# A change to a kernel

A Trainium2 kernel in Tile for eight cores. Each change is traced through the code before it is run; then its result is given, and at the end why.

## The inputs

From the reference program:

~~~python
kernel_name = 'mk_decoder_preln_d1_seqx_r8_3c7f6a'
~~~

The reference program's inputs, by name, type and shape, before any split over the cores:

~~~text
x: bfloat16 [64, 128, 128]
ctx_1024: bfloat16 [64, 77, 128]
L0_attn_Wq: bfloat16 [128, 128]
L0_attn_bq: bfloat16 [128]
L0_attn_Wk: bfloat16 [128, 128]
L0_attn_bk: bfloat16 [128]
L0_attn_Wv: bfloat16 [128, 128]
L0_attn_bv: bfloat16 [128]
L0_attn_Wo: bfloat16 [128, 128]
L0_attn_bo: bfloat16 [128]
L0_xattn_Wq: bfloat16 [16, 128, 8]
L0_xattn_bq: bfloat16 [16, 8]
L0_xattn_Wk: bfloat16 [16, 128, 8]
L0_xattn_bk: bfloat16 [16, 8]
L0_xattn_Wv: bfloat16 [16, 128, 8]
L0_xattn_bv: bfloat16 [16, 8]
L0_xattn_Wo: bfloat16 [128, 128]
L0_xattn_bo: bfloat16 [128]
L0_ffn_router_w: bfloat16 [128, 8]
L0_ffn_up_w: bfloat16 [7, 128, 512]
L0_ffn_gate_w: bfloat16 [7, 128, 512]
L0_ffn_down_w: bfloat16 [7, 512, 128]
L0_ffn_shared_up_w: bfloat16 [128, 512]
L0_ffn_shared_gate_w: bfloat16 [128, 512]
L0_ffn_shared_down_w: bfloat16 [512, 128]
~~~

## The kernel

This version passes the check below.

~~~python
import numpy as np
import ml_dtypes
import concourse.bass as bass
from concourse import mybir
from concourse.libnrt import get_dma_mask_from_physical, logical_to_physical_core_id, PhysicalAddress
BF = mybir.dt.bfloat16
F32 = mybir.dt.float32
ACT = mybir.ActivationFunctionType
OP = mybir.AluOpType
AX = mybir.AxisListType
PSUM = bass.MemoryType.PSUM
ALL = ("core_a", "core_b", "hbm")
NB, S, D, H, DH, T = 8, 128, 128, 16, 8, 77
NE, HID = 8, 512
SCALE = DH ** -0.5
def input_shard_spec():
    return {"x": (ALL, None, None), "ctx_1024": (ALL, None, None)}
def _consts():
    p = np.arange(128)
    d = p % 8
    ident = np.eye(128, dtype=np.float32)
    rot_t = np.zeros((128, 128), np.float32)
    for e in range(128):
        if e % 8 < 4:
            rot_t[e + 4, e] = -1.0
        else:
            rot_t[e - 4, e] = 1.0
    ones_m = np.zeros((128, 4, 32), np.float32)
    for j in range(4):
        ones_m[:, j, 8 * j:8 * j + 8] = 1.0
    ones_row = np.ones((128, 256), np.float32)
    cb = np.concatenate([ident, rot_t, ones_m.reshape(128, 128), ones_row], 1).astype(ml_dtypes.bfloat16)
    inv = 1.0 / 10000.0 ** ((d % 4).astype(np.float32) / 4.0)
    ang = inv[:, None].astype(np.float32) * np.arange(128, dtype=np.float32)[None, :]
    hm = np.stack([(p % 32) // 8 == j for j in range(4)], 1).astype(np.float32)
    cf = np.concatenate([np.cos(ang), np.sin(ang), hm], 1).astype(np.float32)
    return cb, cf
def kernel(tc, ins, outs):
    nc = tc.nc
    out = outs[0]
    cb_np, cf_np = _consts()
    cb_d = nc.inline_tensor(cb_np, name="cst_b")
    cf_d = nc.inline_tensor(cf_np, name="cst_f")
    from contextlib import ExitStack
    with ExitStack() as es:
        cp = es.enter_context(tc.tile_pool(name="const", bufs=1))
        wk = es.enter_context(tc.tile_pool(name="work", bufs=2))
        x_sb = cp.tile([128, NB, D], BF, name="x_sb")
        xr = ins["x"][:, :, :].rearrange("b s d -> s b d")
        cb = cp.tile([128, 640], BF, name="cb")
        cf = cp.tile([128, 260], F32, name="cf")
        wq = cp.tile([128, 4, 128], BF, name="wq")
        brow = cp.tile([1, 8, 128], BF, name="brow")
        ctx_sb = cp.tile([T, NB, D], BF, name="ctx_sb")
        xw = cp.tile([128, 4, 128], BF, name="xw")
        rw = cp.tile([128, NE], BF, name="rw")
        upw = cp.tile([128, NE, HID], BF, name="upw")
        gtw = cp.tile([128, NE, HID], BF, name="gtw")
        dnw = cp.tile([128, NE, 4, D], BF, name="dnw")
        def row(eng, i, ap):
            eng.dma_start(brow[:, i], ap.rearrange("(o d) -> o d", o=1))
        nc.sync.dma_start(x_sb[:, 0:2], xr[:, 0:2])
        nc.scalar.dma_start(cb[:], cb_d[:, :])
        nc.sync.dma_start(wq[:, 0], ins["L0_attn_Wq"][:, :])
        nc.scalar.dma_start(x_sb[:, 2:8], xr[:, 2:8])
        nc.sync.dma_start(wq[:, 1], ins["L0_attn_Wk"][:, :])
        nc.scalar.preload_act_table_set("natural_log_exp_and_others")
        nc.scalar.dma_start(ctx_sb[:], ins["ctx_1024"][:, :, :].rearrange("b s d -> s b d"))
        row(nc.sync, 0, ins["L0_attn_bq"][:])
        row(nc.sync, 1, ins["L0_attn_bk"][:])
        nc.sync.dma_start(cf[:], cf_d[:, :])
        row(nc.sync, 5, ins["L0_xattn_bk"][:, :].rearrange("h k -> (h k)"))
        nc.sync.dma_start(wq[:, 2], ins["L0_attn_Wv"][:, :])
        nc.sync.dma_start(wq[:, 3], ins["L0_attn_Wo"][:, :])
        row(nc.sync, 2, ins["L0_attn_bv"][:])
        row(nc.sync, 3, ins["L0_attn_bo"][:])
        for i, n in enumerate(["Wk", "Wv", "Wq"]):
            nc.gpsimd.dma_start(xw[:, (i + 1) % 3].rearrange("d (h k) -> d h k", h=H), ins["L0_xattn_" + n][:, :, :].rearrange("h d k -> d h k"))
        for i, n in ((4, "bq"), (6, "bv")):
            row(nc.sync, i, ins["L0_xattn_" + n][:, :].rearrange("h k -> (h k)"))
        row(nc.sync, 7, ins["L0_xattn_bo"][:])
        nc.sync.dma_start(xw[:, 3], ins["L0_xattn_Wo"][:, :])
        nc.sync.dma_start(rw[:], ins["L0_ffn_router_w"][:, :])
        nc.sync.dma_start(gtw[:, 7], ins["L0_ffn_shared_gate_w"][:, :])
        nc.sync.dma_start(upw[:, 7], ins["L0_ffn_shared_up_w"][:, :])
        nc.sync.dma_start(dnw[:, 7], ins["L0_ffn_shared_down_w"][:, :].rearrange("(c h) d -> h c d", h=128))
        nc.sync.dma_start(gtw[:, 0:7], ins["L0_ffn_gate_w"][:, :, :].rearrange("e d h -> d e h"))
        nc.sync.dma_start(upw[:, 0:7], ins["L0_ffn_up_w"][:, :, :].rearrange("e d h -> d e h"))
        for e in range(7):
            nc.sync.dma_start(dnw[:, e], ins["L0_ffn_down_w"][e, :, :].rearrange("(c h) d -> h c d", h=128))
        ident, rot2, ones_r = cb[:, 0:128], cb[:, 0:256], cb[:, 384:512]
        rot_t = cb[:, 128:256]
        csT, hm = cf[:, 0:256].rearrange("p (z s) -> p z s", z=2), cf[:, 256:260]
        ones256 = cb[:, 384:640]
        wT = cp.tile([128, 6, 128], BF, name="wT")
        bcol = cp.tile([128, 8], F32, name="bcol")
        bcb = cp.tile([128, 6], BF, name="bcb")
        crow = cp.tile([128, 2, 128], BF, name="crow")
        rrow = cp.tile([128, 4, 128], BF, name="rrow")
        nc.vector.memset(crow[:], 0.0)
        nc.vector.memset(rrow[:], 0.0)
        x1 = cp.tile([128, NB, D], F32, name="x1")
        x2 = cp.tile([128, NB, D], F32, name="x2")
        yT = cp.tile([128, 3, NB * S], BF, name="yT")
        vm = cp.tile([128, NB, H, 9], BF, name="vm")
        kT = cp.tile([128, NB * S], BF, name="kT")
        qbd = cp.tile([128, 2, 4, NB * S], BF, name="qbd")
        ctxT = cp.tile([128, NB * T], BF, name="ctxT")
        kxT = cp.tile([128, NB * T], BF, name="kxT")
        vx = cp.tile([T, NB, H, 9], BF, name="vx")
        warm = cp.tile([128, 128], BF, name="warm")
        nc.vector.memset(warm[:], 0.0)
        eps = cp.tile([128, 1], F32, name="eps")
        nc.vector.memset(eps[:], 1e-5)
        nc.vector.memset(vm[:, :, :, 8:9], 1.0)
        nc.vector.memset(vx[:, :, :, 8:9], 1.0)
        stage = cp.tile([128, 8, NB * D], BF, name="stage")
        with tc.tile_pool(name="pt", bufs=2, space=PSUM) as pt, tc.tile_pool(name="spool", bufs=2, space=PSUM) as spool, \
                tc.tile_pool(name="opool", bufs=1, space=PSUM) as opool, tc.tile_pool(name="fpool", bufs=1, space=PSUM) as fpool, tc.tile_pool(name="ppool", bufs=8) as ppool:
            one11 = cb[0:1, 384:385]
            def bias_cols(ps, lo, idx):
                for i, bi in enumerate(idx):
                    nc.tensor.matmul(ps[:, lo + i:lo + i + 1], brow[:, bi], one11, start=True, stop=True)
            def wprep_qk():
                wps = pt.tile([128, 512], F32, name="wps", tag="pt")
                nc.tensor.matmul(wps[:, 0:256], wq[:, 0], rot2, start=True, stop=True)
                nc.tensor.matmul(wps[:, 256:512], wq[:, 1], rot2, start=True, stop=True)
                bps = pt.tile([128, 512], F32, name="bps", tag="pt")
                bias_cols(bps, 0, [0, 1])
                fill(6)
                nc.vector.tensor_copy(bcb[:, 0:2], bps[:, 0:2])
                nc.vector.tensor_copy(wT[:, 0:4].rearrange("p a b -> p (a b)"), wps[:])
                for w in range(2):
                    nc.tensor.matmul(bps[0:1, 128 + 128 * w:256 + 128 * w], bcb[:, w:w + 1], rot_t, start=True, stop=True)
                nc.scalar.copy(rrow[0:1, 2:4].rearrange("p a b -> p (a b)"), brow[:, 0:2].rearrange("p a b -> p (a b)"))
                nc.scalar.copy(rrow[0:1, 0:2].rearrange("p a b -> p (a b)"), bps[0:1, 128:384])
            fpt = fpool.tile([128, 512], F32, name="fp")
            wtile = fpt[:, 384:512]
            def fill(n):
                for i in range(n):
                    nc.tensor.matmul(wtile, warm[:], warm[:], start=True, stop=True)
            def wprep_vo():
                wps = pt.tile([128, 512], F32, name="wps2", tag="pt")
                nc.tensor.matmul(wps[:, 0:128], wq[:, 2], ident, start=True, stop=True)
                nc.tensor.matmul(wps[:, 128:256], wq[:, 3], ident, start=True, stop=True)
                nc.scalar.copy(wT[:, 4:6].rearrange("p a b -> p (a b)"), wps[:, 0:256])
            def wprep_x():
                bps = pt.tile([128, 512], F32, name="bps2", tag="pt")
                bias_cols(bps, 0, [4, 2, 6])
                nc.vector.tensor_copy(bcol[:, 4:5], bps[:, 0:1])
                nc.vector.tensor_copy(bcb[:, 4:6], bps[:, 1:3])
                nc.tensor.matmul(bps[0:1, 128:256], bcb[:, 4:5], wT[:, 5], start=True, stop=True)
                nc.tensor.matmul(bps[0:1, 256:384], bcb[:, 5:6], xw[:, 3], start=True, stop=True)
                nc.vector.tensor_tensor(crow[0:1, 0], bps[0:1, 128:256], brow[:, 3], op=OP.add)
                nc.vector.tensor_tensor(crow[0:1, 1], bps[0:1, 256:384], brow[:, 7], op=OP.add)
            def ln_stats(src, ps, fin=True):
                n = 2 * len(ps)
                mv = wk.tile([128, 6, 2], F32, name="mv", bufs=6)
                st = wk.tile([128, 6, 6], F32, name="st", bufs=4)
                for i in range(n):
                    nc.vector.bn_stats(st[:, i], src[:, 2 * ps[0] + i])
                for i in range(n):
                    nc.vector.bn_aggr(mv[:, i], st[:, i])
                rstd = wk.tile([128, 6], F32, name="rstd", bufs=6)
                if fin:
                    ln_rstd(mv, rstd, n)
                return mv, rstd
            def ln_rstd(mv, rstd, n=2):
                lv = wk.tile([128, 6], F32, name="lv", bufs=4)
                nc.scalar.activation(lv[:, 0:n], mv[:, 0:n, 1], ACT.Ln, bias=eps[:])
                nc.scalar.activation(rstd[:, 0:n], lv[:, 0:n], ACT.Exp, scale=-0.5)
            def ln_y(src, p, mv, rstd, o, eng, y=None):
                if y is None:
                    y = wk.tile([128, 2, D], BF, name="y", bufs=4)
                if eng == "pool":
                    nm = wk.tile([128, 2], F32, name="nm", bufs=4)
                    nc.gpsimd.tensor_scalar(nm[:], mv[:, o:o + 2, 0], -1.0, 1.0, op0=OP.mult, op1=OP.mult)
                for i in range(2):
                    if eng == "pool":
                        nc.gpsimd.tensor_scalar(y[:, i], src[:, 2 * p + i], nm[:, i:i + 1], rstd[:, o + i:o + i + 1], op0=OP.add, op1=OP.mult)
                    else:
                        nc.vector.tensor_scalar(y[:, i], src[:, 2 * p + i], mv[:, o + i, 0:1], rstd[:, o + i:o + i + 1], op0=OP.subtract, op1=OP.mult)
                return y
            def ln_tp(y):
                tp = pt.tile([128, 512], BF, name="tp", tag="pt")
                for i in range(2):
                    nc.tensor.transpose(tp[:, i * 128:(i + 1) * 128], y[:, i], ident)
                return tp
            def ln_t(y, p, ph, eng):
                tp = ln_tp(y)
                (nc.scalar.copy if eng == "act" else nc.vector.tensor_copy)(yT[:, ph, p * 256:(p + 1) * 256], tp[:, 0:256])
            def masks(ph, p, qr, npool):
                for j in range(4):
                    qo = qbd[:, ph, j, p * 256:(p + 1) * 256]
                    if j < npool:
                        nc.gpsimd.tensor_scalar(qo, qr[:], hm[:, j:j + 1], 1.0, op0=OP.mult, op1=OP.mult)
                    else:
                        nc.vector.tensor_scalar(qo, qr[:], hm[:, j:j + 1], None, op0=OP.mult)
            def proj(p, w):
                ps = slice(p * 256, (p + 1) * 256)
                qp = pt.tile([128, 2, 256], F32, name="qp", tag="pt")
                for z in range(2):
                    nc.tensor.matmul(qp[:, z], rrow[:, w if z else 2 + w], ones256, start=True, stop=False)
                    nc.tensor.matmul(qp[:, z], wT[:, 2 * w + z], yT[:, 0, ps], start=False, stop=True)
                return qp
            def rope(p, w, qp):
                tt = wk.tile([128, 2, 256], BF, name="tt", bufs=4)
                nc.vector.tensor_tensor(tt[:].rearrange("p z (b s) -> p z b s", b=2), qp[:].rearrange("p z (b s) -> p z b s", b=2),
                                        csT.unsqueeze(2).to_broadcast([128, 2, 2, 128]), op=OP.mult)
                if w == 0:
                    qr = wk.tile([128, 256], BF, name="qr", bufs=3)
                    nc.vector.tensor_tensor(qr[:], tt[:, 0], tt[:, 1], op=OP.add)
                    masks(0, p, qr, 0)
                else:
                    nc.vector.tensor_tensor(kT[:, p * 256:(p + 1) * 256], tt[:, 0], tt[:, 1], op=OP.add)
            def prep_v(p):
                vp = pt.tile([128, 2, 128], F32, name="vp", tag="pt")
                for i in range(2):
                    nc.tensor.matmul(vp[:, i], yT[:, 0, (2 * p + i) * 128:(2 * p + i + 1) * 128], wT[:, 4], start=True, stop=True)
                nc.scalar.copy(vm[:, 2 * p:2 * p + 2, :, 0:8].rearrange("p b h d -> p (b h) d"), vp[:].rearrange("p b (h d) -> p (b h) d", h=H))
            def xproj(p):
                qp = pt.tile([128, 256], F32, name="xqp", tag="pt")
                nc.tensor.matmul(qp[:], xw[:, 0], yT[:, 1, p * 256:(p + 1) * 256], start=True, stop=True)
                qr = wk.tile([128, 256], BF, name="qr", bufs=3)
                nc.vector.tensor_scalar(qr[:], qp[:], bcol[:, 4:5], None, op0=OP.add)
                masks(1, p, qr, 0)
            def ctx_t():
                tp = spool.tile([128, 2, 4, 128], F32, name="sp")
                tb = tp[:].rearrange("p a h q -> p (a h q)").bitcast(BF).rearrange("p (a q) -> p a q", a=2)
                for b in range(NB):
                    nc.tensor.transpose(tb[:, b // 4, (b % 4) * 80:(b % 4) * 80 + T], ctx_sb[:, b], ident[0:T, 0:T])
                for g in range(2):
                    nc.scalar.copy(ctxT[:, g * 4 * T:(g + 1) * 4 * T].rearrange("p (b t) -> p b t", b=4),
                                   tb[:, g, 0:320].rearrange("p (b t) -> p b t", b=4)[:, :, 0:T])
            def ctx_k():
                n4 = 4 * T
                kp = spool.tile([128, 2, 4, 128], F32, name="sp")
                kf = kp[:].rearrange("p a h q -> p a (h q)")
                bias_cols(kf[:, 0], 400, [5])
                nc.scalar.copy(bcol[:, 5:6], kf[:, 0, 400:401])
                for g in range(2):
                    nc.tensor.matmul(kf[:, g, 0:n4], xw[:, 1], ctxT[:, g * n4:(g + 1) * n4], start=True, stop=True)
                nc.scalar.activation(kxT[:].rearrange("p (g n) -> p g n", g=2), kf[:, :, 0:n4], ACT.Identity, bias=bcol[:, 5:6])
            def ctx_v():
                vp = spool.tile([128, 2, 4, 128], F32, name="sp")
                for b in range(NB):
                    nc.tensor.matmul(vp[0:T, b // 4, b % 4], ctxT[:, b * T:(b + 1) * T], xw[:, 2], start=True, stop=True)
                nc.scalar.copy(vx[:, :, :, 0:8].rearrange("p b h d -> p (b h) d"), vp[0:T].rearrange("p g b (h d) -> p (g b h) d", h=H))
            cfg = [(kT, vm, 128, x_sb, x1), (kxT, vx, T, x1, x2)]
            pbs, sps, fps = {}, {}, {}
            def score(t, k):
                ph, p = divmod(t, 4)
                kt, nk = cfg[ph][0], cfg[ph][2]
                b = 2 * p + k // 2
                sp = sps[t, k] = spool.tile([128, 2, 4, 128], F32, name="sp")
                for gg in range(2):
                    g = 2 * (k % 2) + gg
                    nc.tensor.matmul(sp[0:nk, gg], kt[32 * g:32 * g + 32, b * nk:(b + 1) * nk],
                                     qbd[32 * g:32 * g + 32, ph, :, b * 128:(b + 1) * 128], start=True, stop=True)
            def expo(t, k):
                ph, p = divmod(t, 4)
                nk = cfg[ph][2]
                if k % 2 == 0:
                    pbs[t, k // 2] = ppool.tile([128, H, 128], BF, name="pb")
                sp = sps.pop((t, k))
                pq = pbs[t, k // 2][0:nk, 8 * (k % 2):8 * (k % 2) + 8]
                nc.scalar.activation(pq.rearrange("p h q -> p (h q)"), sp[0:nk].rearrange("p a h q -> p (a h q)"), ACT.Exp, scale=SCALE)
                if ph == 0:
                    nc.gpsimd.affine_select(pq, pq, pattern=[[0, 8], [1, 128]], compare_op=OP.is_ge, fill=0.0, base=0, channel_multiplier=-1)
            def av(t, bi):
                ph, p = divmod(t, 4)
                vt, nk = cfg[ph][1:3]
                if bi == 0:
                    fps[t, 0] = opool.tile([128, 2, H, 9], F32, name="ol")
                pb = pbs.pop((t, bi))
                for h in range(H):
                    nc.tensor.matmul(fps[t, 0][:, bi, h], pb[0:nk, h], vt[:, 2 * p + bi, h], start=True, stop=True)
            def norm(t):
                ol = fps.pop((t, 0))
                rl = wk.tile([128, 2, H], F32, name="rl", bufs=3)
                nc.vector.reciprocal(rl[:], ol[:, :, :, 8])
                on = fps[t, 1] = wk.tile([128, 2, H, 8], BF, name="on", bufs=3)
                nc.vector.tensor_tensor(on[:], ol[:, :, :, 0:8], rl[:].unsqueeze(3).to_broadcast([128, 2, H, 8]), op=OP.mult)
            def otr(t):
                on = fps.pop((t, 1))
                fp = fps[t, 2] = fpt
                tp = fp[:, 0:128].bitcast(BF)
                for bi in range(2):
                    nc.tensor.transpose(tp[:, bi * 128:(bi + 1) * 128], on[:, bi].rearrange("p h d -> p (h d)"), ident)
                oT = fps[t, 3] = wk.tile([128, 256], BF, name="oT", bufs=3)
                nc.vector.tensor_copy(oT[:], tp[:, 0:256])
            def wout(t):
                ph, p = divmod(t, 4)
                fp, oT = fps.pop((t, 2)), fps.pop((t, 3))
                wo = wT[:, 5] if ph == 0 else xw[:, 3]
                res, dst = cfg[ph][3:]
                yp = fp[:, 128:384].rearrange("p (b d) -> p b d", b=2)
                for bi in range(2):
                    nc.tensor.matmul(yp[:, bi], ones_r, crow[:, ph], start=True, stop=False)
                    nc.tensor.matmul(yp[:, bi], oT[:, bi * 128:(bi + 1) * 128], wo, start=False, stop=True)
                nc.vector.tensor_tensor(dst[:, 2 * p:2 * p + 2], yp, res[:, 2 * p:2 * p + 2], op=OP.add)
            E_ = mybir.EngineType
            with tc.manual_schedule(engines={E_.PE, E_.Activation, E_.DVE, E_.Pool}):
                fill(34)
                mv0, rs0 = ln_stats(x_sb, [0])
                wprep_qk()
                fill(12)
                y0 = ln_y(x_sb, 0, mv0, rs0, 0, "dve")
                ln_t(y0, 0, 0, "act")
                mv3, rs3 = ln_stats(x_sb, [1, 2, 3])
                fill(4)
                ys = {q: ln_y(x_sb, q, mv3, rs3, 2 * q - 2, "pool") for q in (1, 2, 3)}
                qp = proj(0, 0)
                kp = proj(0, 1)
                rope(0, 0, qp)
                rope(0, 1, kp)
                ctx_t()
                ln_t(ys.pop(1), 1, 0, "act")
                wprep_vo()
                ctx_k()
                prep_v(0)
                fill(4)
                ctx_v()
                prep_v(1)
                score(0, 0)
                wprep_x()
                lnx = {}
                FILL = [4, 3, 3, 2, 0, 0, 0, 0]
                for t in range(8):
                    p = t + 1
                    expo(t, 0)
                    score(t, 1)
                    if p < 4:
                        if p > 1:
                            prep_v(p)
                        qp = proj(p, 0)
                        rope(p, 0, qp)
                    if t > 0:
                        av(t - 1, 0)
                    if 2 <= t < 6:
                        lnx[t - 2] = ln_stats(x1, [t - 2], False)
                    fill(FILL[t])
                    expo(t, 1)
                    score(t, 2)
                    if 2 <= t < 6:
                        ln_rstd(*lnx[t - 2])
                    if p < 4:
                        kp = proj(p, 1)
                        rope(p, 1, kp)
                    if t > 0:
                        av(t - 1, 1)
                        norm(t - 1)
                    if 3 <= t < 7:
                        xproj(t - 3)
                    if 2 <= t < 6:
                        ys[t - 2] = ln_y(x1, t - 2, lnx[t - 2][0], lnx[t - 2][1], 0, "dve" if t == 2 else "pool")
                    fill(FILL[t])
                    expo(t, 2)
                    score(t, 3)
                    if t < 2:
                        tpl = ln_tp(ys.pop(t + 2))
                    fill(FILL[t])
                    if t > 2:
                        otr(t - 1)
                    expo(t, 3)
                    if t < 2:
                        nc.scalar.copy(yT[:, 0, (t + 2) * 256:(t + 3) * 256], tpl[:, 0:256])
                    if t < 7:
                        score(t + 1, 0)
                    if t in (1, 2):
                        otr(t - 1)
                    if t > 0:
                        wout(t - 1)
                    if 2 <= t < 6:
                        ln_t(ys.pop(t - 2), t - 2, 1, "dve")
                    if t >= 4:
                        nc.gpsimd.memset(stage[:, 2 * t - 8:2 * t - 6].rearrange("p r f -> p (r f)").bitcast(F32), 0.0)
                av(7, 0)
                av(7, 1)
                norm(7)
                otr(7)
                wout(7)
            def layernorm(src, p, ph, y):
                mv, rstd = ln_stats(src, [p])
                ln_y(src, p, mv, rstd, 0, "dve", y)
                ln_t(y, p, ph, "dve")
            yx = cp.tile([128, NE, NB * S], BF, name="yx")
            for g in range(2):
                y = wk.tile([128, 4, D], BF, name="y4")
                layernorm(x2, 2 * g, 2, y[:, 0:2])
                layernorm(x2, 2 * g + 1, 2, y[:, 2:4])
                gs = slice(g * 512, (g + 1) * 512)
                lp = pt.tile([128, 4, NE], F32, name="lp", tag="pt")
                for i in range(4):
                    b = g * 4 + i
                    nc.tensor.matmul(lp[:, i], yT[:, 2, b * 128:(b + 1) * 128], rw[:], start=True, stop=True)
                mx = wk.tile([128, 4], F32, name="mx")
                nc.vector.tensor_reduce(mx[:], lp[:], axis=AX.X, op=OP.max)
                lm = wk.tile([128, 4, NE], F32, name="lm")
                nc.vector.tensor_tensor(lm[:], lp[:], mx[:].unsqueeze(2).to_broadcast([128, 4, NE]), op=OP.subtract)
                ex = wk.tile([128, 4, NE], F32, name="ex")
                nc.scalar.activation(ex[:], lm[:], ACT.Exp)
                sm = wk.tile([128, 4], F32, name="sm")
                nc.vector.tensor_reduce(sm[:], ex[:], axis=AX.X, op=OP.add)
                pr = wk.tile([128, 4], F32, name="pr")
                nc.vector.reciprocal(pr[:], sm[:])
                oh = wk.tile([128, 4, NE], F32, name="oh")
                nc.vector.tensor_single_scalar(oh[:], lm[:], 0.0, op=OP.is_ge)
                mk = wk.tile([128, 4, NE], F32, name="mk")
                nc.vector.tensor_tensor(mk[:], oh[:], pr[:].unsqueeze(2).to_broadcast([128, 4, NE]), op=OP.mult)
                for e in range(7):
                    ys = wk.tile([128, 4, D], BF, name="ys")
                    for i in range(4):
                        nc.gpsimd.tensor_scalar(ys[:, i], y[:, i], mk[:, i, e:e + 1], 2.0, op0=OP.mult, op1=OP.mult)
                    tp = pt.tile([128, 512], BF, name="tp", tag="pt")
                    for i in range(4):
                        nc.tensor.transpose(tp[:, i * 128:(i + 1) * 128], ys[:, i], ident)
                    nc.vector.tensor_copy(yx[:, e, gs], tp[:])
        fin = cp.tile([128, NB, D], BF, name="fin")
        with tc.tile_pool(name="pg", bufs=2, space=PSUM) as pg, tc.tile_pool(name="pa", bufs=1, space=PSUM) as pa, tc.tile_pool(name="hp", bufs=6) as hp:
            for g in range(2):
                gs = slice(g * 512, (g + 1) * 512)
                acc = pa.tile([128, 4, 128], F32, name=f"acc{g}")
                order = [7, 0, 1, 2, 3, 4, 5, 6]
                for n, e in enumerate(order):
                    hs = []
                    for c in range(4):
                        gp = pg.tile([128, 512], F32, name="gp")
                        up = pg.tile([128, 512], F32, name="up")
                        nc.tensor.matmul(gp[:], gtw[:, e, c * 128:(c + 1) * 128], yT[:, 2, gs], start=True, stop=True)
                        nc.tensor.matmul(up[:], upw[:, e, c * 128:(c + 1) * 128], (yT[:, 2] if e == 7 else yx[:, e])[:, gs], start=True, stop=True)
                        sg = hp.tile([128, 512], BF, name="sg")
                        nc.scalar.activation(sg[:], gp[:], ACT.Silu)
                        hd = hp.tile([128, 512], BF, name="hd")
                        nc.vector.tensor_tensor(hd[:], up[:], sg[:], op=OP.mult)
                        hs.append(hd)
                    for i in range(4):
                        for c in range(4):
                            nc.tensor.matmul(acc[:, i], hs[c][:, i * 128:(i + 1) * 128], dnw[:, e, c], start=(n == 0 and c == 0 and i == 0), stop=(n == 7 and c == 3), skip_group_check=True)
                nc.vector.tensor_tensor(fin[:, g * 4:(g + 1) * 4], acc[:], x2[:, g * 4:(g + 1) * 4], op=OP.add)
        with tc.collective(replica_groups=[list(range(8))], shared_outs=[stage[:]], sems=1) as cc:
            (recv,) = cc.sems
            for arm in tc.SwitchCoreId([mybir.EngineType.Pool], n=128):
                rank = arm.logical % 8
                base = arm.logical - rank
                tgt = logical_to_physical_core_id(base, arm.node_id_4)
                if rank == 0:
                    tot = 0
                    for r in range(1, 8):
                        src = logical_to_physical_core_id(base + r, arm.node_id_4)
                        tot += bin(get_dma_mask_from_physical(src, tgt)).count("1")
                    cc.wait_entry_barrier(synchronizes=[stage[:]])
                    cc.wait_inc(recv, tot, acquire=[stage[:]])
                else:
                    ta = PhysicalAddress.from_phys(tgt)
                    cc.remote_dma(stage[:, rank], fin[:].rearrange("p b d -> p (b d)"), remote_sem=recv, pid=ta.pnc, routing_id=ta.rid,
                                  dma_engine_mask=get_dma_mask_from_physical(int(arm) % 128, tgt))
        ov = out[:, :, :].rearrange("(r b) s d -> s r b d", r=8)
        nc.sync.dma_start(ov[:, 0], fin[:])
        nc.sync.dma_start(ov[:, 1:8], stage[:, 1:8].rearrange("p r (b d) -> p r b d", b=NB))
~~~

## The check

Each version is built for the chip and then run in the instruction-level simulator with its race detector on. The run must end, and the outputs must be finite and agree with the reference within bounds. A version can fail by a data race, a semaphore race, a deadlock, NaN or inf, wrong values, a read of memory that it has not written, or a refusal by the build. The simulator fills memory that was never written with NaN and refuses most reads of bytes that still belong to an earlier tile. Tile gives a tile its slot at its first write; tiles of one tag take their slots in the order in which the code first writes them, while other ready work may be reordered; a deadlock over slots is found when the kernel is built. The race detector takes semaphore waits and drains, with what follows from them, as order. Queue order serves between TensorE's matmuls and transposes, except in the row-tile case below; on another engine it does not order a compute instruction's write after an earlier compute instruction's read, whatever the distance. It also counts as data races, when nothing orders them, two engines on one PSUM bank and 32-partition quadrant, reads included; two matmuls from different row tiles of one tiling mode into one bank and quadrant; and two Pool instructions in which different Q7 cores both read or both write the same 16 partitions, the cores being counted from each operand's start partition. A wait on an engine's compute instruction covers its earlier compute instructions. Most reads of SBUF or PSUM bytes last written under another tensor's name are refused, padding included.

## Change 1, to the kernel above

~~~diff
--- before.py
+++ after.py
@@ -5,6 +5,8 @@
 from concourse.libnrt import get_dma_mask_from_physical, logical_to_physical_core_id, PhysicalAddress
 BF = mybir.dt.bfloat16
 F32 = mybir.dt.float32
+I32 = mybir.dt.int32
+U16 = mybir.dt.uint16
 ACT = mybir.ActivationFunctionType
 OP = mybir.AluOpType
 AX = mybir.AxisListType
@@ -12,6 +14,8 @@
 ALL = ("core_a", "core_b", "hbm")
 NB, S, D, H, DH, T = 8, 128, 128, 16, 8, 77
 NE, HID = 8, 512
+RW = 132
+NOV = 7
 SCALE = DH ** -0.5
 def input_shard_spec():
     return {"x": (ALL, None, None), "ctx_1024": (ALL, None, None)}
@@ -25,22 +29,33 @@
             rot_t[e + 4, e] = -1.0
         else:
             rot_t[e - 4, e] = 1.0
-    ones_m = np.zeros((128, 4, 32), np.float32)
-    for j in range(4):
-        ones_m[:, j, 8 * j:8 * j + 8] = 1.0
     ones_row = np.ones((128, 256), np.float32)
-    cb = np.concatenate([ident, rot_t, ones_m.reshape(128, 128), ones_row], 1).astype(ml_dtypes.bfloat16)
+    tri = np.triu(np.ones((128, 128), np.float32), 1)
+    cb = np.concatenate([ident, rot_t, tri, ones_row], 1).astype(ml_dtypes.bfloat16)
     inv = 1.0 / 10000.0 ** ((d % 4).astype(np.float32) / 4.0)
     ang = inv[:, None].astype(np.float32) * np.arange(128, dtype=np.float32)[None, :]
     hm = np.stack([(p % 32) // 8 == j for j in range(4)], 1).astype(np.float32)
     cf = np.concatenate([np.cos(ang), np.sin(ang), hm], 1).astype(np.float32)
-    return cb, cf
+    e8, s7 = np.arange(8.0), np.arange(7.0)
+    rows = [1024 * e8, 8 - e8,
+            np.tile(128 * (s7 + 1), (7, 1)).ravel(),
+            (np.arange(7)[None, :] <= np.arange(6)[:, None]).ravel() * 1.0,
+            np.repeat(s7, 6),
+            128 * (1 + s7)]
+    row = np.concatenate(rows)
+    cr = np.concatenate([np.tile(row, (128, 1)), p[:, None] + 128.0 * e8[None, :]], 1).astype(np.float32)
+    ci = np.tile(np.arange(1024, dtype=np.float16), (128, 1))
+    return cb, cf, cr, ci
 def kernel(tc, ins, outs):
     nc = tc.nc
     out = outs[0]
-    cb_np, cf_np = _consts()
+    cb_np, cf_np, cr_np, ci_np = _consts()
+    NR = cr_np.shape[1]
     cb_d = nc.inline_tensor(cb_np, name="cst_b")
     cf_d = nc.inline_tensor(cf_np, name="cst_f")
+    cr_d = nc.inline_tensor(cr_np, name="cst_r")
+    ci_d = nc.inline_tensor(ci_np, name="cst_i")
+    disp = nc.dram_tensor("disp", [NE * 1024, RW], U16)
     from contextlib import ExitStack
     with ExitStack() as es:
         cp = es.enter_context(tc.tile_pool(name="const", bufs=1))
@@ -81,6 +96,12 @@
         row(nc.sync, 7, ins["L0_xattn_bo"][:])
         nc.sync.dma_start(xw[:, 3], ins["L0_xattn_Wo"][:, :])
         nc.sync.dma_start(rw[:], ins["L0_ffn_router_w"][:, :])
+        cr = cp.tile([128, NR], F32, name="cr")
+        nc.sync.dma_start(cr[:], cr_d[:, :])
+        zz = cp.tile([128, 14 * RW], U16, name="zz")
+        nc.gpsimd.memset(zz[:], 0)
+        for i in range(4):
+            nc.sync.dma_start(disp[i * 1792:(i + 1) * 1792, :].rearrange("(p j) c -> p (j c)", p=128), zz[:])
         nc.sync.dma_start(gtw[:, 7], ins["L0_ffn_shared_gate_w"][:, :])
         nc.sync.dma_start(upw[:, 7], ins["L0_ffn_shared_up_w"][:, :])
         nc.sync.dma_start(dnw[:, 7], ins["L0_ffn_shared_down_w"][:, :].rearrange("(c h) d -> h c d", h=128))
@@ -88,8 +109,12 @@
         nc.sync.dma_start(upw[:, 0:7], ins["L0_ffn_up_w"][:, :, :].rearrange("e d h -> d e h"))
         for e in range(7):
             nc.sync.dma_start(dnw[:, e], ins["L0_ffn_down_w"][e, :, :].rearrange("(c h) d -> h c d", h=128))
+        ci = cp.tile([128, 1024], mybir.dt.float16, name="ci")
+        nc.sync.dma_start(ci[:], ci_d[:, :])
         ident, rot2, ones_r = cb[:, 0:128], cb[:, 0:256], cb[:, 384:512]
-        rot_t = cb[:, 128:256]
+        rot_t, tri = cb[:, 128:256], cb[:, 256:384]
+        offs = np.cumsum([0, 8, 8, 49, 42, 42, 7, 8])
+        c_reg, c_ramp, c_thr, c_le, c_s, c_row, c_tok = [cr[:, offs[i]:offs[i + 1]] for i in range(7)]
         csT, hm = cf[:, 0:256].rearrange("p (z s) -> p z s", z=2), cf[:, 256:260]
         ones256 = cb[:, 384:640]
         wT = cp.tile([128, 6, 128], BF, name="wT")
@@ -184,7 +209,7 @@
             def ln_tp(y):
                 tp = pt.tile([128, 512], BF, name="tp", tag="pt")
                 for i in range(2):
-                    nc.tensor.transpose(tp[:, i * 128:(i + 1) * 128], y[:, i], ident)
+                    nc.tensor.transpose(tp[:, i * 128:(i + 1) * 128], y[:, i, 0:D], ident)
                 return tp
             def ln_t(y, p, ph, eng):
                 tp = ln_tp(y)
@@ -299,6 +324,51 @@
                     nc.tensor.matmul(yp[:, bi], ones_r, crow[:, ph], start=True, stop=False)
                     nc.tensor.matmul(yp[:, bi], oT[:, bi * 128:(bi + 1) * 128], wo, start=False, stop=True)
                 nc.vector.tensor_tensor(dst[:, 2 * p:2 * p + 2], yp, res[:, 2 * p:2 * p + 2], op=OP.add)
+            oh = cp.tile([128, NB, NE], BF, name="oh")
+            yext = []
+            for p in range(4):
+                ye_ = cp.tile([128, 2, RW], BF, name=f"yext{p}")
+                nc.gpsimd.tensor_copy(ye_[:].bitcast(F32)[:, :, 65:66], c_tok[:, 2 * p:2 * p + 2].unsqueeze(2))
+                yext.append(ye_)
+            scat = []
+            def router(p):
+                lp = pt.tile([128, 2, 2, NE], F32, name="lp", tag="pt")
+                for i in range(2):
+                    b = 2 * p + i
+                    nc.tensor.matmul(lp[:, 0, i], yT[:, 2, b * 128:(b + 1) * 128], rw[:], start=True, stop=True)
+                mx = wk.tile([128, 2], F32, name="mx")
+                nc.vector.tensor_reduce(mx[:], lp[:, 0], axis=AX.X, op=OP.max)
+                lm = wk.tile([128, 2, NE], F32, name="lm")
+                nc.vector.tensor_tensor(lm[:], lp[:, 0], mx[:].unsqueeze(2).to_broadcast([128, 2, NE]), op=OP.subtract)
+                ex = wk.tile([128, 2, NE], F32, name="ex")
+                nc.scalar.activation(ex[:], lm[:], ACT.Exp)
+                rr = wk.tile([128, 2, NE], F32, name="rr")
+                nc.vector.scalar_tensor_tensor(rr[:], lm[:], 0.0, c_ramp.unsqueeze(1).to_broadcast([128, 2, NE]), op0=OP.is_ge, op1=OP.mult)
+                m2 = wk.tile([128, 2], F32, name="m2")
+                nc.vector.tensor_reduce(m2[:], rr[:], axis=AX.X, op=OP.max)
+                ohp = oh[:, 2 * p:2 * p + 2]
+                nc.vector.tensor_tensor(ohp, rr[:], m2[:].unsqueeze(2).to_broadcast([128, 2, NE]), op=OP.is_equal)
+                sm = wk.tile([128, 2], F32, name="sm")
+                nc.vector.tensor_reduce(sm[:], ex[:], axis=AX.X, op=OP.add)
+                pr = wk.tile([128, 2], F32, name="pr")
+                nc.vector.reciprocal(pr[:], sm[:])
+                nc.vector.tensor_single_scalar(yext[p][:].bitcast(F32)[:, :, 64], pr[:], 2.0, op=OP.mult)
+                nprev = 2 * p
+                pos = lp[:, 1]
+                nc.tensor.matmul(pos.rearrange("p i e -> p (i e)"), tri, ohp.rearrange("p i e -> p (i e)"), start=True, stop=False, skip_group_check=True)
+                for j in range(nprev):
+                    nc.tensor.matmul(pos, ones_r, oh[:, j:j + 1].to_broadcast([128, 2, NE]), start=False, stop=False, skip_group_check=True)
+                nc.tensor.matmul(pos[:, 1], ones_r, oh[:, nprev], start=False, stop=True, skip_group_check=True)
+                ps = wk.tile([128, 2, NE], F32, name="ps")
+                nc.vector.tensor_tensor(ps[:], pos, c_reg.unsqueeze(1).to_broadcast([128, 2, NE]), op=OP.add)
+                nc.vector.tensor_tensor(ps[:], ps[:], ohp, op=OP.mult)
+                sl = wk.tile([128, 2], I32, name="sl")
+                with nc.allow_low_precision("row indices below 8192 are exact"):
+                    nc.vector.tensor_reduce(sl[:], ps[:], axis=AX.X, op=OP.add)
+                for i in range(2):
+                    ins_ = nc.gpsimd.indirect_dma_start(out=disp[:, :], out_offset=bass.IndirectOffsetOnAxis(ap=sl[:, i:i + 1], axis=0),
+                                                        in_=yext[p][:, i].bitcast(U16), in_offset=None)
+                    scat.append(ins_)
             E_ = mybir.EngineType
             with tc.manual_schedule(engines={E_.PE, E_.Activation, E_.DVE, E_.Pool}):
                 fill(34)
@@ -337,12 +407,13 @@
                         rope(p, 0, qp)
                     if t > 0:
                         av(t - 1, 0)
-                    if 2 <= t < 6:
-                        lnx[t - 2] = ln_stats(x1, [t - 2], False)
+                    if t >= 2:
+                        src, q = (x1, t - 2) if t < 6 else (x2, t - 6)
+                        lnx[t - 2] = ln_stats(src, [q], False)
                     fill(FILL[t])
                     expo(t, 1)
                     score(t, 2)
-                    if 2 <= t < 6:
+                    if t >= 2:
                         ln_rstd(*lnx[t - 2])
                     if p < 4:
                         kp = proj(p, 1)
@@ -352,8 +423,11 @@
                         norm(t - 1)
                     if 3 <= t < 7:
                         xproj(t - 3)
-                    if 2 <= t < 6:
-                        ys[t - 2] = ln_y(x1, t - 2, lnx[t - 2][0], lnx[t - 2][1], 0, "dve" if t == 2 else "pool")
+                    if t >= 2:
+                        ys[t - 2] = ln_y(src, q, lnx[t - 2][0], lnx[t - 2][1], 0, "dve" if t == 2 else "pool",
+                                         yext[q][:, :, 0:D] if t >= 6 else None)
+                    if t == 7:
+                        router(0)
                     fill(FILL[t])
                     expo(t, 2)
                     score(t, 3)
@@ -371,73 +445,117 @@
                         otr(t - 1)
                     if t > 0:
                         wout(t - 1)
-                    if 2 <= t < 6:
-                        ln_t(ys.pop(t - 2), t - 2, 1, "dve")
+                    if t >= 2:
+                        ln_t(ys.pop(t - 2), q, 1 if t < 6 else 2, "dve")
                     if t >= 4:
                         nc.gpsimd.memset(stage[:, 2 * t - 8:2 * t - 6].rearrange("p r f -> p (r f)").bitcast(F32), 0.0)
+                mv, rs = ln_stats(x2, [2])
                 av(7, 0)
                 av(7, 1)
                 norm(7)
+                ln_y(x2, 2, mv, rs, 0, "pool", yext[2][:, :, 0:D])
+                router(1)
                 otr(7)
+                ln_t(yext[2], 2, 2, "dve")
                 wout(7)
-            def layernorm(src, p, ph, y):
-                mv, rstd = ln_stats(src, [p])
-                ln_y(src, p, mv, rstd, 0, "dve", y)
-                ln_t(y, p, ph, "dve")
-            yx = cp.tile([128, NE, NB * S], BF, name="yx")
-            for g in range(2):
-                y = wk.tile([128, 4, D], BF, name="y4")
-                layernorm(x2, 2 * g, 2, y[:, 0:2])
-                layernorm(x2, 2 * g + 1, 2, y[:, 2:4])
-                gs = slice(g * 512, (g + 1) * 512)
-                lp = pt.tile([128, 4, NE], F32, name="lp", tag="pt")
-                for i in range(4):
-                    b = g * 4 + i
-                    nc.tensor.matmul(lp[:, i], yT[:, 2, b * 128:(b + 1) * 128], rw[:], start=True, stop=True)
-                mx = wk.tile([128, 4], F32, name="mx")
-                nc.vector.tensor_reduce(mx[:], lp[:], axis=AX.X, op=OP.max)
-                lm = wk.tile([128, 4, NE], F32, name="lm")
-                nc.vector.tensor_tensor(lm[:], lp[:], mx[:].unsqueeze(2).to_broadcast([128, 4, NE]), op=OP.subtract)
-                ex = wk.tile([128, 4, NE], F32, name="ex")
-                nc.scalar.activation(ex[:], lm[:], ACT.Exp)
-                sm = wk.tile([128, 4], F32, name="sm")
-                nc.vector.tensor_reduce(sm[:], ex[:], axis=AX.X, op=OP.add)
-                pr = wk.tile([128, 4], F32, name="pr")
-                nc.vector.reciprocal(pr[:], sm[:])
-                oh = wk.tile([128, 4, NE], F32, name="oh")
-                nc.vector.tensor_single_scalar(oh[:], lm[:], 0.0, op=OP.is_ge)
-                mk = wk.tile([128, 4, NE], F32, name="mk")
-                nc.vector.tensor_tensor(mk[:], oh[:], pr[:].unsqueeze(2).to_broadcast([128, 4, NE]), op=OP.mult)
-                for e in range(7):
-                    ys = wk.tile([128, 4, D], BF, name="ys")
-                    for i in range(4):
-                        nc.gpsimd.tensor_scalar(ys[:, i], y[:, i], mk[:, i, e:e + 1], 2.0, op0=OP.mult, op1=OP.mult)
-                    tp = pt.tile([128, 512], BF, name="tp", tag="pt")
-                    for i in range(4):
-                        nc.tensor.transpose(tp[:, i * 128:(i + 1) * 128], ys[:, i], ident)
-                    nc.vector.tensor_copy(yx[:, e, gs], tp[:])
+                mv, rs = ln_stats(x2, [3])
+                router(2)
+                ln_y(x2, 3, mv, rs, 0, "dve", yext[3][:, :, 0:D])
+                ln_t(yext[3], 3, 2, "dve")
+                router(3)
+                nc.scalar.preload_act_table_set("silu_and_others")
+            tot = pt.tile([128, NE], F32, name="tot", tag="pt")
+            for i in range(NB):
+                nc.tensor.matmul(tot[:], ones_r, oh[:, i], start=(i == 0), stop=(i == NB - 1))
+            sc = wk.tile([1, 8, 64], F32, name="sc", bufs=1)
+            NT = sc[:, 1, 0:7]
+            nc.vector.tensor_tensor(sc[:, 0, 0:49].rearrange("o (e k) -> o e k", k=7), tot[0:1, 0:7].unsqueeze(2).to_broadcast([1, 7, 7]),
+                                    c_thr[0:1].rearrange("o (e k) -> o e k", k=7), op=OP.is_gt)
+            nc.vector.tensor_reduce(NT, sc[:, 0, 0:49].rearrange("o (e k) -> o e k", k=7), axis=AX.X, op=OP.add)
+            nc.vector.tensor_tensor(sc[:, 2, 0:42].rearrange("o (e f) -> o e f", f=7), NT.unsqueeze(1).to_broadcast([1, 6, 7]),
+                                    c_le[0:1].rearrange("o (e f) -> o e f", f=7), op=OP.mult)
+            nc.vector.tensor_reduce(sc[:, 3, 0:6], sc[:, 2, 0:42].rearrange("o (e f) -> o e f", f=7), axis=AX.X, op=OP.add)
+            ind = sc[:, 4, 0:42].rearrange("o (s e) -> o s e", e=6)
+            nc.vector.tensor_tensor(ind, sc[:, 3, 0:6].unsqueeze(1).to_broadcast([1, 7, 6]), c_s[0:1].rearrange("o (s e) -> o s e", e=6), op=OP.is_le)
+            nc.vector.tensor_reduce(sc[:, 5, 0:7], ind, axis=AX.X, op=OP.add)
+            nc.vector.tensor_tensor(sc[:, 6, 0:42].rearrange("o (s e) -> o s e", e=6), ind, NT[:, 0:6].unsqueeze(1).to_broadcast([1, 7, 6]), op=OP.mult)
+            nc.vector.tensor_reduce(sc[:, 7, 0:7], sc[:, 6, 0:42].rearrange("o (s e) -> o s e", e=6), axis=AX.X, op=OP.add)
+            dyn = wk.tile([1, 2, 8], I32, name="dyn", bufs=1)
+            nc.vector.tensor_single_scalar(dyn[:, 0, 0:7], sc[:, 5, 0:7], 512.0, op=OP.mult)
+            nc.vector.scalar_tensor_tensor(sc[:, 7, 8:15], sc[:, 7, 0:7], -128.0, c_row[0:1], op0=OP.mult, op1=OP.add)
+            nc.vector.scalar_tensor_tensor(dyn[:, 1, 0:7], sc[:, 5, 0:7], 1024.0, sc[:, 7, 8:15], op0=OP.mult, op1=OP.add)
         fin = cp.tile([128, NB, D], BF, name="fin")
-        with tc.tile_pool(name="pg", bufs=2, space=PSUM) as pg, tc.tile_pool(name="pa", bufs=1, space=PSUM) as pa, tc.tile_pool(name="hp", bufs=6) as hp:
+        ye = cp.tile([128, 14, RW], U16, name="ye")
+        yet = cp.tile([128, 14, 128], BF, name="yet")
+        nc.sync.dma_start(ye[:, 0:7], disp[0:7168, :].rearrange("(e r p) c -> r p e c", e=7, p=128)[0])
+        _, ex_off = nc.values_load_multi_w_load_instructions(dyn[0:1, 0, 0:7], engines=[mybir.EngineType.PE], min_val=0, max_val=6 * 512)
+        for k, (eng, et) in enumerate([(nc.sync, mybir.EngineType.SP), (nc.scalar, mybir.EngineType.Activation)]):
+            lo, hi = [(0, 7), (7, 7)][k]
+            if lo == hi:
+                continue
+            _, rb = nc.values_load_multi_w_load_instructions(dyn[0:1, 1, lo:hi], engines=[et], min_val=0, max_val=7040)
+            for s_ in range(lo, hi):
+                eng.dma_start(ye[:, 7 + s_], disp[bass.ds(rb[s_ - lo], 128), :])
+        with tc.tile_pool(name="pg", bufs=2, space=PSUM) as pg, tc.tile_pool(name="pa", bufs=1, space=PSUM) as pa, \
+                tc.tile_pool(name="pd", bufs=2, space=PSUM) as pd, tc.tile_pool(name="hp", bufs=6) as hp:
+            acc = [pa.tile([128, 4, 128], F32, name=f"acc{g}") for g in range(2)]
+            gw, uw, dw = [w[:].rearrange(r) for w, r in ((gtw, "p e h -> p (e h)"), (upw, "p e h -> p (e h)"), (dnw, "p e c d -> p (e c d)"))]
             for g in range(2):
                 gs = slice(g * 512, (g + 1) * 512)
-                acc = pa.tile([128, 4, 128], F32, name=f"acc{g}")
-                order = [7, 0, 1, 2, 3, 4, 5, 6]
-                for n, e in enumerate(order):
-                    hs = []
+                hs = []
+                for c in range(4):
+                    gp = pg.tile([128, 512], F32, name="gp")
+                    up = pg.tile([128, 512], F32, name="up")
+                    nc.tensor.matmul(gp[:], gtw[:, 7, c * 128:(c + 1) * 128], yT[:, 2, gs], start=True, stop=True)
+                    nc.tensor.matmul(up[:], upw[:, 7, c * 128:(c + 1) * 128], yT[:, 2, gs], start=True, stop=True)
+                    sg = hp.tile([128, 512], BF, name="sg")
+                    nc.scalar.activation(sg[:], gp[:], ACT.Silu)
+                    hd = hp.tile([128, 512], BF, name="hd")
+                    nc.vector.tensor_tensor(hd[:], up[:], sg[:], op=OP.mult)
+                    hs.append(hd)
+                for i in range(4):
                     for c in range(4):
-                        gp = pg.tile([128, 512], F32, name="gp")
-                        up = pg.tile([128, 512], F32, name="up")
-                        nc.tensor.matmul(gp[:], gtw[:, e, c * 128:(c + 1) * 128], yT[:, 2, gs], start=True, stop=True)
-                        nc.tensor.matmul(up[:], upw[:, e, c * 128:(c + 1) * 128], (yT[:, 2] if e == 7 else yx[:, e])[:, gs], start=True, stop=True)
-                        sg = hp.tile([128, 512], BF, name="sg")
-                        nc.scalar.activation(sg[:], gp[:], ACT.Silu)
-                        hd = hp.tile([128, 512], BF, name="hd")
-                        nc.vector.tensor_tensor(hd[:], up[:], sg[:], op=OP.mult)
-                        hs.append(hd)
-                    for i in range(4):
-                        for c in range(4):
-                            nc.tensor.matmul(acc[:, i], hs[c][:, i * 128:(i + 1) * 128], dnw[:, e, c], start=(n == 0 and c == 0 and i == 0), stop=(n == 7 and c == 3), skip_group_check=True)
-                nc.vector.tensor_tensor(fin[:, g * 4:(g + 1) * 4], acc[:], x2[:, g * 4:(g + 1) * 4], op=OP.add)
+                        nc.tensor.matmul(acc[g][:, i], hs[c][:, i * 128:(i + 1) * 128], dnw[:, 7, c], start=(c == 0 and i == 0), stop=False, skip_group_check=True)
+            def slots(lo, hi):
+                tp = pd.tile([128, 512], BF, name="tpe", tag="pd")
+                for s_ in range(lo, hi):
+                    nc.tensor.transpose(tp[:, (s_ - lo) * 128:(s_ - lo + 1) * 128], ye[:, s_].bitcast(BF)[:, 0:128], ident)
+                nc.scalar.copy(yet[:, lo:hi].rearrange("p s q -> p (s q)"), tp[:, 0:(hi - lo) * 128])
+            def expert_tile(s_):
+                if s_ < 7:
+                    w = lambda m, c: m[:, s_ * 512 + c * 128:s_ * 512 + (c + 1) * 128]
+                else:
+                    w = lambda m, c: m[:, bass.ds(ex_off[s_ - 7] + c * 128, 128)]
+                yf = ye[:, s_].bitcast(F32)
+                pm = hp.tile([128, 1024], BF, name="pm", bufs=3)
+                nc.vector.tensor_scalar(pm[:], ci[:], yf[:, 65:66], None, op0=OP.is_equal)
+                gp = pg.tile([128, 512], F32, name="gp")
+                up = pg.tile([128, 512], F32, name="up")
+                for c in range(4):
+                    nc.tensor.matmul(gp[:, c * 128:(c + 1) * 128], w(gw, c), yet[:, s_], start=True, stop=True)
+                for c in range(4):
+                    nc.tensor.matmul(up[:, c * 128:(c + 1) * 128], w(uw, c), yet[:, s_], start=True, stop=True)
+                sg = hp.tile([128, 512], BF, name="sg")
+                nc.scalar.activation(sg[:], gp[:], ACT.Silu)
+                hd = hp.tile([128, 512], BF, name="hd")
+                nc.vector.tensor_tensor(hd[:], up[:], sg[:], op=OP.mult)
+                rp = pd.tile([128, 512], F32, name="rp", tag="pd")
+                for c in range(4):
+                    nc.tensor.matmul(rp[:, 0:128], hd[:, c * 128:(c + 1) * 128], w(dw, c), start=(c == 0), stop=(c == 3))
+                rs_ = hp.tile([128, 128], BF, name="rs")
+                nc.scalar.activation(rs_[:], rp[:, 0:128], ACT.Copy, scale=yf[:, 64:65])
+                for i in range(NB):
+                    nc.tensor.matmul(acc[i // 4][:, i % 4], pm[:, i * 128:(i + 1) * 128], rs_[:], start=False, stop=(s_ == 13), skip_group_check=True)
+            slots(0, 4)
+            slots(4, 7)
+            for s_ in range(7):
+                expert_tile(s_)
+            slots(7, 11)
+            slots(11, 14)
+            for s_ in range(7, 14):
+                expert_tile(s_)
+            for g in range(2):
+                nc.vector.tensor_tensor(fin[:, g * 4:(g + 1) * 4], acc[g][:], x2[:, g * 4:(g + 1) * 4], op=OP.add)
         with tc.collective(replica_groups=[list(range(8))], shared_outs=[stage[:]], sems=1) as cc:
             (recv,) = cc.sems
             for arm in tc.SwitchCoreId([mybir.EngineType.Pool], n=128):
~~~

### Trace

Step 1. Hunks in order.
- Constants: `ones_m` gives way to `tri` in `cb` columns 256:384, width still 640. New `cr` (164 F32 columns), `ci` (fp16 0..1023), DRAM `disp` [8192, 132] U16.
- Loads: `cr`, `zz` memset, four zeroing DMAs to `disp`, `ci`; slices `c_reg`..`c_tok`.
- `ln_tp` slices `y[:, i, 0:D]`.
- `oh`, `yext0..3`, `router(p)`: PSUM `lp` in tag `pt`, DVE chain, Pool scatter.
- Loop: norm three now runs at t = 6, 7; `router(0)` at t = 7; new tail; old dense routing and `yx` removed.
- `tot`, `sc`, `dyn`, registers, gathers into `ye`.
- FFN: shared expert dense, then 14 tiles of 128 rows; pools `pg`, `pa`, `pd`, `hp`.

Step 2. Constant slices. Widths 8, 8, 49, 42, 42, 7, 8 give `offs` 0, 8, 16, 65, 107, 149, 156, 164, matching `rows` followed by the token columns. `ones_r` at 384:512 is unmoved, and nothing printed used 256:384 before.

Step 3. Does zeroing cover all that is read? Each DMA takes 1792 = 128*14 rows, and four make 7168. `zz` holds 14*132 columns, all memset. Scatters to expert 7 land in rows 7168..8191, which nothing reads: the first gather is `disp[0:7168]`, and the dynamic one starts at most at 7040 and ends at 7168. Every row read has been written.

Step 4. Are x2 and yT ready in the fixed engine order? `wout(4)` at t = 5 writes x2 pair 0, and t = 6 does `ln_stats(x2,[0])`. `wout(5)` at t = 6 writes pair 1, read at t = 7. `ln_t(ys.pop(4), 0, 2)` at t = 6 fills yT 0:256 before `router(0)`. At t = 7, `ln_t` fills pair 1 before `router(1)`; `wout(6)` precedes the statistics of pair 2; `ln_t(yext[2])` precedes `router(2)`; `wout(7)` precedes pair 3; `ln_t(yext[3])` precedes `router(3)`. The `ys` keys 4 and 5 exist when popped. Every producer stands earlier in the text.

Step 5. Is `yext` whole when scattered? Columns 0:128 come from `ln_y`, F32 word 64 from `pr`*2 in `router`, and word 65 from the Pool copy of `c_tok`. That makes 128+2+2 = 132 U16 values, all under the same tile. Pool touches only SBUF here.

Step 6. The `lp` bank. The logits use `start=True` twice; the second clears bits but not data, as the Trainium skill's PSUM page states. `pos` then starts with a 16-column matmul that sets its bits, so later `start=False` matmuls add. It waits on `ohp`, which follows the DVE reads of `lp[:, 0]`, so the bank has no open read. For p = 0: block 0 gets the triangular count, and block 1 additionally gets `ones_r @ oh[:,0]`. For p = 3: six broadcasts, then block 6 onto block 7. `pos[:, 0]` never gets `stop=True`: does that matter? The same page says last_mm has no observable effect, and `skip_group_check=True` is passed. `tri = triu(...,1)` counts k < m, so positions are exclusive and unique.

Step 7. Slots of `pt` (2). All uses of `lp` lie inside `router`, and those of `tp` inside `ln_t`, so at each first write the tile two back has its last access earlier in the text. No cycle. Other `wk` tags have at least two slots and short lives.

Step 8. Scatter indices. `sl` = 1024*e + position, exact in fp32 and below 8192. The reduce to I32 sits under `allow_low_precision`. Indices are unique within a DMA, as the Trainium skill's DMA page demands.

Step 9. What orders zeroing, scatters and gathers on `disp`? `scat` collects instructions and is never used, so no manual edge exists; order rests on Tile tracking accesses to a DRAM tensor. The printed lines use `disp` itself as operand in all three kinds of access, scatter included with `disp[:, :]`, so the range seen covers everything. The described dependency hook records RAW, WAR and WAW per instruction. Whether it includes a raw `dram_tensor` is not shown; this is the largest open risk, not an established fault.

Step 10. Overflow arithmetic. `NT_e` counts k with tot > 128*(k+1), which is ceil(n/128)-1. Each is below n/128, so the sum over experts is below 8: seven slots suffice. Example: counts 300 for expert 0 and 100 for expert 1 give NT = 2, 0, and C = 2,2,... Slot 0: no C<=0, E = 0, row 128. Slot 1: row 256. Slot 2 with the rest zero: E = 6, start = 2, row 6144+128*(3-2) = 6272, a zero tile. Slot 6 with all NT zero: 6144+896 = 7040, the stated maximum. A weight offset of at most 3072+384+128 = 3584 stays inside 4096.

Step 11. PSUM banks in the FFN: `gp`, `up` 2 each, `acc0`, `acc1`, `pd` 2, total 8. Do the two accumulators share a tag? If so, bufs=1 would deadlock. The kernel names tiles held in `tp`, `kp`, `vp`, `sp` all "sp" within a two-slot pool of 4 KiB tiles; with two banks for `pt` and one each for `opool` and `fpool`, only name-keyed tags fit eight banks. Thus `acc0`/`acc1` and `yext0..3` are separate.

Step 12. Expert tile shapes. gp[h,tok] comes from weights [d,128] and `yet` [d,128]; `rp`[tok,d] from `hd` chunk c and `dw` chunk c. Scaling after the down projection equals the old scaling before `up`, both being linear. `pm` compares fp16 integers, exact below 2048, with the token word; `acc[i//4][:, i%4]` receives block i. Empty rows have zero y, zero scale and token 0, so they add zero.

Step 13. `acc` flags. Only c = 0, i = 0 of the shared expert starts each bank; later columns find bits clear and overwrite, then add. The start must stay first: TensorE same-bank pairs keep queue order under the bank tracker. Each accumulator has its own bank, so g = 1's start does not disturb g = 0.

Step 14. Operands. `ye` slot stride 264 bytes keeps F32 views aligned to 4. The Copy activation takes a [128,1] scale; the activation-table page allows per-partition pointers. Transposes are BF16 to BF16 PSUM with unit step. `tot` is the only PSUM input of its DVE instruction. `yx` (16 KiB) goes and about 16 KiB arrives, so space barely moves.

Step 15. Weighing. No certain fault appears. The riskiest new access is the gather `ye[:, 0:7]` from `disp` after eight scatters. It is closed by the same-tensor operands `disp[:, :]` and `disp[0:7168, :]`, provided Tile tracks that tensor; a DRAM data race would be the alternative, then a builder refusal over the dynamic operands. The forecast is a pass.

Verdict before the run: it passes the check (chance of passing: 73 in 100).

### Result

The version passed the check.

## Why change 1 passed

A near version produced NaN or inf:

~~~text
concourse.bass_interp.WorkerFailure: Worker process crashed during simulation: 1 (exit code 1), 2 (exit code 1), 3 (exit code 1), 4 (exit code 1), 5 (exit code 1), 6 (exit code 1), 7 (exit code 1), 8 (exit code 1)
Worker 1 raised bass_rust.NonfiniteError: yext0_196 has 1 nan elements, 0.005918560606060606%
(The other workers' errors are in this exception's `raised`, and on stderr.)
~~~

From that version to this one:

~~~diff
--- before.py
+++ after.py
@@ -7,4 +7,5 @@
 F32 = mybir.dt.float32
 I32 = mybir.dt.int32
+U16 = mybir.dt.uint16
 ACT = mybir.ActivationFunctionType
 OP = mybir.AluOpType
@@ -55,5 +56,5 @@
     cr_d = nc.inline_tensor(cr_np, name="cst_r")
     ci_d = nc.inline_tensor(ci_np, name="cst_i")
-    disp = nc.dram_tensor("disp", [NE * 1024, RW], BF)
+    disp = nc.dram_tensor("disp", [NE * 1024, RW], U16)
     from contextlib import ExitStack
     with ExitStack() as es:
@@ -98,6 +99,6 @@
         cr = cp.tile([128, NR], F32, name="cr")
         nc.sync.dma_start(cr[:], cr_d[:, :])
-        zz = cp.tile([128, 14 * RW], BF, name="zz")
-        nc.gpsimd.memset(zz[:], 0.0)
+        zz = cp.tile([128, 14 * RW], U16, name="zz")
+        nc.gpsimd.memset(zz[:], 0)
         for i in range(4):
             nc.sync.dma_start(disp[i * 1792:(i + 1) * 1792, :].rearrange("(p j) c -> p (j c)", p=128), zz[:])
@@ -367,5 +368,5 @@
                 for i in range(2):
                     ins_ = nc.gpsimd.indirect_dma_start(out=disp[:, :], out_offset=bass.IndirectOffsetOnAxis(ap=sl[:, i:i + 1], axis=0),
-                                                        in_=yext[p][:, i], in_offset=None)
+                                                        in_=yext[p][:, i].bitcast(U16), in_offset=None)
                     scat.append(ins_)
             E_ = mybir.EngineType
@@ -485,5 +486,5 @@
             nc.vector.scalar_tensor_tensor(dyn[:, 1, 0:7], sc[:, 5, 0:7], 1024.0, sc[:, 7, 8:15], op0=OP.mult, op1=OP.add)
         fin = cp.tile([128, NB, D], BF, name="fin")
-        ye = cp.tile([128, 14, RW], BF, name="ye")
+        ye = cp.tile([128, 14, RW], U16, name="ye")
         yet = cp.tile([128, 14, 128], BF, name="yet")
         nc.sync.dma_start(ye[:, 0:7], disp[0:7168, :].rearrange("(e r p) c -> r p e c", e=7, p=128)[0])
@@ -519,5 +520,5 @@
                 tp = pd.tile([128, 512], BF, name="tpe", tag="pd")
                 for s_ in range(lo, hi):
-                    nc.tensor.transpose(tp[:, (s_ - lo) * 128:(s_ - lo + 1) * 128], ye[:, s_, 0:128], ident)
+                    nc.tensor.transpose(tp[:, (s_ - lo) * 128:(s_ - lo + 1) * 128], ye[:, s_].bitcast(BF)[:, 0:128], ident)
                 nc.scalar.copy(yet[:, lo:hi].rearrange("p s q -> p (s q)"), tp[:, 0:(hi - lo) * 128])
             def expert_tile(s_):
~~~

The weak spot is the row that carries mixed data. Each `yext` row holds 128 BF16 values, then two F32 words: `pr` doubled in word 64 and the token number from `c_tok` in word 65. Read as BF16, each F32 word becomes two values, and the low half of an arbitrary F32 such as `pr` can have an all-ones exponent with a nonzero mantissa, which is a BF16 NaN.

The near version declared `disp`, `zz` and `ye` as `BF` and scattered `in_=yext[p][:, i]` as BF16. Its run stopped with "yext0_196 has 1 nan elements". The percentage agrees with 1 in 128*132 = 16896, the size of one `yext[p][:, i]` source. The token words cannot give it: `yext0` holds tokens 0 to 255, whose low half in F32 is zero. The 128 BF16 values cannot either, since this version computes the same ones and its outputs are finite. That leaves the low half of one `pr` word.

This version scatters `yext[p][:, i].bitcast(U16)` into a `U16` `disp` and gathers into a `U16` `ye`, so integer bits are moved and no value can be NaN. The BF16 view returns only in `ye[:, s_].bitcast(BF)[:, 0:128]`, which stops before the packed words; `yf` reads those as F32.

On a chip. No chip run of this version is shown, and a pass in the simulator leaves that open.

The trace in hindsight. The outcome was right, but the step nearest the real risk missed it. Step 5 asks whether `yext` is whole and counts "128+2+2 = 132 U16 values", without asking how the two F32 words read as BF16; Step 14 checks only the alignment of the F32 views. Step 15 names the `disp` gather as riskiest, not the scatter's dtype.

Step 7 is false at "Other `wk` tags have at least two slots": `sc` and `dyn` are declared with `bufs=1`, which is harmless because each is allocated once. It also places all uses of `tp` inside `ln_t`, while at t < 2 `tpl` is copied outside it.

Step 10's ceil(n/128)-1 gives -1 for an expert with no tokens, where `NT` is 0; the bound of seven slots stands.

Step 13 leans on the bank tracker to keep the start first. For two TensorE accesses to one bank Tile adds nothing beyond queue order, so only the order in which these matmuls are queued keeps it there.

Step 9 rested on unseen tracking of `disp`; the pass settles that in the simulator, and Step 8's index bounds with it.

To carry over. When a change packs F32 words into a BF16 tile and moves whole rows, check the dtype of every operand that covers the packed words: with an integer view for the move no value can be NaN, and a BF16 view belongs only over the true BF16 columns.
